# A change to a kernel

A Trainium2 kernel in Tile for eight cores. Each change is traced through the code before it is run; then its result is given, and at the end why.

## The inputs

From the reference program:

~~~python
kernel_name = 'mk_xattn_seq_d1_seqx_r2_5494d4'
~~~

The reference program's inputs, by name, type and shape, before any split over the cores:

~~~text
x: bfloat16 [8, 512, 512]
ctx_1024: bfloat16 [8, 120, 512]
L0_xattn_Wq: bfloat16 [512, 512]
L0_xattn_Wkv: bfloat16 [1024, 512]
L0_xattn_Wo: bfloat16 [512, 512]
L0_xattn_bo: bfloat16 [512]
L0_xattn_ln_q_g: bfloat16 [512]
L0_xattn_ln_q_b: bfloat16 [512]
L0_xattn_ln_kv_g: bfloat16 [512]
L0_xattn_ln_kv_b: bfloat16 [512]
L0_xattn_W1: bfloat16 [2048, 512]
L0_xattn_b1: bfloat16 [2048]
L0_xattn_W2: bfloat16 [512, 2048]
L0_xattn_b2: bfloat16 [512]
~~~

## The kernel

This version passes the check below.

~~~python
from concourse import mybir, bass
from concourse.libnrt import PhysicalAddress, get_dma_mask_from_physical, logical_to_physical_core_id
BF = mybir.dt.bfloat16
F32 = mybir.dt.float32
ALU = mybir.AluOpType
ACTF = mybir.ActivationFunctionType
AXX = mybir.AxisListType.X
AX = ("core_a", "core_b", "hbm")
D, H, HD, FF, NQ, NK = 512, 16, 32, 2048, 512, 120
EPS = 1e-5
SCALE = HD ** -0.5
def input_shard_spec():
    return {
        "x": (AX, None, None),
        "ctx_1024": (AX, None, None),
        "L0_xattn_Wkv": (AX, None),
        "L0_xattn_Wo": (AX, None),
        "L0_xattn_W1": (AX, None),
        "L0_xattn_W2": (None, AX),
    }
def kernel(tc, ins, outs):
    nc = tc.nc
    out = outs[0]
    W = {k[len("L0_xattn_"):]: v for k, v in ins.items() if k.startswith("L0_xattn_")}
    x_in, c_in = ins["x"], ins["ctx_1024"]
    groups = [list(range(8))]
    ET = mybir.EngineType
    with tc.sbuf_pool(name="sb", bufs=1) as p, tc.psum_pool(name="pS", bufs=3) as pS, \
            tc.psum_pool(name="pT", bufs=2) as pTp, tc.psum_pool(name="pG", bufs=3) as pG:
        def bank(pool, tag, dt=F32):
            return pool.tile([128, 512] if dt == F32 else [128, 1024], dt, name=tag, tag=tag)
        psS = lambda dt=F32: bank(pS, "psS", dt)
        psT = lambda dt=F32: bank(pTp, "psT", dt)
        psG = lambda dt=F32: bank(pG, "psG", dt)
        wq = p.tile([128, 4, 512], BF, name="wq")
        wkv = p.tile([128, 512], BF, name="wkv")
        wo = p.tile([64, 512], BF, name="wo")
        w1 = p.tile([128, 2, 512], BF, name="w1")
        w2 = p.tile([128, 4, 256], BF, name="w2")
        xs = p.tile([128, 4, 512], BF, name="xs")
        cs = p.tile([NK, 512], BF, name="cs")
        pr = [p.tile([8, 128], BF, name=f"pr{i}") for i in range(2)]
        pb = p.tile([16, 128], BF, name="pb")
        bo_b = p.tile([128, 512], BF, name="bo_b")
        b2_b = p.tile([128, 512], BF, name="b2_b")
        ident = p.tile([128, 128], BF, name="ident")
        mhalf = p.tile([128, 5], F32, name="mhalf")
        wkvt = p.tile([128, 4, 128], BF, name="wkvt")
        wot = p.tile([128, 4, 64], BF, name="wot")
        w1t = p.tile([128, 4, 256], BF, name="w1t")
        w2t = p.tile([128, 2, 512], BF, name="w2t")
        WQ = p.tile([128, 4, 4, 128], BF, name="WQ")
        WKV = p.tile([128, 8, 4, 128], BF, name="WKV")
        WO = p.tile([128, 8, 4, 64], BF, name="WO")
        W1 = p.tile([128, 8, 4, 256], BF, name="W1")
        W2 = p.tile([128, 8, 2, 512], BF, name="W2")
        gath = p.tile([128, 4, 8, 512], BF, name="gath")
        st = p.tile([128, 5, 6], F32, name="st")
        mv = p.tile([128, 5, 2], F32, name="mv")
        rs = p.tile([128, 5], F32, name="rs")
        xh = p.tile([128, 4, 512], BF, name="xh")
        ch = p.tile([NK, 512], BF, name="ch")
        prc = p.tile([128, 16], F32, name="prc")
        b1c = p.tile([128, 16], F32, name="b1c")
        xT = p.tile([128, 4, 512], BF, name="xT")
        cT = p.tile([128, 4, NK], BF, name="cT")
        qT = p.tile([128, 4, 512], BF, name="qT")
        kT = p.tile([128, 4, NK], BF, name="kT")
        v = p.tile([NK, 16, 33], BF, name="v")
        xb = p.tile([128, 4, 512], BF, name="xb")
        nmx = p.tile([128, 2, 2, 4, 4], BF, name="nmx")
        pT = p.tile([NK, 2, 16, 256], BF, name="pT")
        o = p.tile([128, 4, 512], BF, name="o")
        oT = p.tile([128, 4, 512], BF, name="oT")
        rden = p.tile([128, 4, 2, 8], F32, name="rden")
        x1 = p.tile([128, 4, 512], BF, name="x1")
        x1b = p.tile([128, 4, 512], BF, name="x1b")
        x1T = p.tile([128, 4, 512], BF, name="x1T")
        hT = p.tile([128, 16, 512], BF, name="hT")
        y = p.tile([128, 4, 512], BF, name="y")
        with tc.collective(replica_groups=groups, sems=10,
                           shared_outs=[t[:] for t in (WKV, WO, W1, W2, gath)]) as cc, \
                tc.manual_schedule(engines={ET.PE, ET.Activation, ET.DVE, ET.Pool}):
            wqv = W["Wq"][:, :].rearrange("(t p) c -> p t c", p=128)
            def par(eng, i, nm):
                eng.dma_start(out=pr[i // 2][4 * (i % 2):4 * (i % 2) + 4, :], in_=W[nm][:].rearrange("(a b) -> a b", b=128))
            nc.scalar.preload_act_table(ACTF.Exp)
            par(nc.gpsimd, 0, "ln_q_g")
            par(nc.gpsimd, 1, "ln_q_b")
            for t in range(2):
                nc.sync.dma_start(out=xs[:, t], in_=x_in[0, t * 128:(t + 1) * 128, :])
            nc.sync.dma_start(out=wkv[:], in_=W["Wkv"][:, :])
            nc.sync.dma_start(out=wq[:, 0:2], in_=wqv[:, 0:2])
            nc.sync.dma_start(out=cs[:], in_=c_in[0])
            nc.sync.dma_start(out=wq[:, 2:4], in_=wqv[:, 2:4])
            par(nc.sync, 2, "ln_kv_g")
            par(nc.sync, 3, "ln_kv_b")
            for t in range(2, 4):
                nc.sync.dma_start(out=xs[:, t], in_=x_in[0, t * 128:(t + 1) * 128, :])
            nc.gpsimd.memset(ident[:], 0.0)
            nc.gpsimd.affine_select(out=ident[:], in_=ident[:], compare_op=ALU.not_equal, fill=1.0, base=0,
                                    pattern=[[-1, 128]], channel_multiplier=1)
            nc.gpsimd.memset(mhalf[:], -0.5)
            nc.gpsimd.memset(v[:, :, 32:33], 1.0)
            def bcast(i, dst, src):
                inc = cc.remote_dma_broadcast_einops(
                    dst[:].rearrange("p r a b -> p r (a b)"), src[:].rearrange("p a b -> p (a b)"),
                    remote_sem=cc.sems[i], repeat="R p f -> S p R f")
                return lambda: cc.wait_inc(cc.sems[i], inc, acquire=[dst[:]])
            def stats(i, src, n):
                nc.vector.bn_stats(st[:n, i], src)
                nc.vector.bn_aggr(mv[:n, i], st[:n, i])
            def rstd(lo, hi, n):
                nc.gpsimd.tensor_scalar(rs[:n, lo:hi], mv[:n, lo:hi, 1], EPS, None, ALU.add)
                nc.gpsimd.tensor_tensor(rs[:n, lo:hi], rs[:n, lo:hi], mhalf[:n, lo:hi], ALU.pow)
            def norm(i, dst, src, n):
                nc.vector.tensor_scalar(dst, src, mv[:n, i, 0:1], rs[:n, i:i + 1], ALU.subtract, ALU.mult)
            def affine(eng, dst, src, g, b):
                if eng == "a":
                    nc.scalar.activation(dst, src, ACTF.Identity, bias=prc[:, b:b + 1], scale=prc[:, g:g + 1])
                else:
                    nc.vector.tensor_scalar(dst, src, prc[:, g:g + 1], prc[:, b:b + 1], ALU.mult, ALU.add)
            ps = psG(BF)
            for k in range(4):
                nc.tensor.transpose(ps[:, k * 128:(k + 1) * 128], wkv[:, k * 128:(k + 1) * 128], ident[:])
            nc.scalar.copy(wkvt[:].rearrange("p a b -> p (a b)"), ps[:, :512])
            def par_columns(i):
                ps = psT(BF)
                nc.tensor.transpose(ps[:, :8], pr[i][:], ident[:8, :8])
                nc.scalar.copy(prc[:, 8 * i:8 * i + 8], ps[:, :8])
            stats(0, xs[:, 0], 128)
            rstd(0, 1, 128)
            stats(1, xs[:, 1], 128)
            rstd(1, 2, 128)
            norm(0, xh[:, 0], xs[:, 0], 128)
            norm(1, xh[:, 1], xs[:, 1], 128)
            wait_kv = bcast(0, WKV, wkvt)
            stats(4, cs[:], NK)
            nc.gpsimd.dma_start(out=wo[:], in_=W["Wo"][:, :])
            nc.gpsimd.dma_start(out=w1[:], in_=W["W1"][:, :].rearrange("(t p) c -> p t c", p=128))
            rstd(4, 5, NK)
            nc.gpsimd.dma_start(out=w2[:], in_=W["W2"][:, :].rearrange("(t p) c -> p t c", p=128))
            nc.gpsimd.dma_start(out=pb[:], in_=W["b1"][:].rearrange("(a b) -> a b", b=128))
            def x_transposes(hf, pool, between):
                tl = [pool(BF) for _ in range(2)]
                for t in range(2):
                    if t:
                        between()
                    for k in range(4):
                        c0 = (k % 2) * 256 + t * 128
                        nc.tensor.transpose(tl[k // 2][:, c0:c0 + 128], xh[:, 2 * hf + t, k * 128:(k + 1) * 128], ident[:])
                return tl
            def x_evacuate(hf, tl, engs):
                for k in (0, 2, 1, 3):
                    affine(engs[k // 2], xT[:, k, hf * 256:(hf + 1) * 256], tl[k // 2][:, (k % 2) * 256:(k % 2 + 1) * 256],
                           k, 4 + k)
            def wq_transposes(m2, pool):
                ps = pool(BF)
                for mm in range(2):
                    for k in range(4):
                        nc.tensor.transpose(ps[:, (mm * 4 + k) * 128:(mm * 4 + k + 1) * 128],
                                            wq[:, 2 * m2 + mm, k * 128:(k + 1) * 128], ident[:])
                return WQ[:, 2 * m2:2 * m2 + 2], ps[:].rearrange("p (m k o) -> p m k o", m=2, k=4)
            dst, src = wq_transposes(0, psS)
            nc.scalar.copy(dst, src)
            tx = x_transposes(0, psS, lambda: par_columns(0))
            dst, src = wq_transposes(1, psG)
            x_evacuate(0, tx, "av")
            par_columns(1)
            norm(4, ch[:], cs[:], NK)
            nc.vector.tensor_copy(dst, src)
            def queries(hf, m2, eng, between=None):
                ps = psG()
                qs = slice(hf * 256, (hf + 1) * 256)
                for mm in range(2):
                    for k in (2, 3, 0, 1):
                        nc.tensor.matmul(ps[:, mm * 256:(mm + 1) * 256], lhsT=WQ[:, 2 * m2 + mm, k], rhs=xT[:, k, qs],
                                         start=k == 2, stop=k == 1)
                    if between and mm == 0:
                        between()
                dst, src = qT[:, 2 * m2:2 * m2 + 2, qs], ps[:].rearrange("p (m q) -> p m q", m=2)
                if eng == "a":
                    nc.scalar.mul(dst, src, SCALE)
                else:
                    nc.vector.tensor_scalar(dst, src, SCALE, None, ALU.mult)
            def keys(m2):
                ps = psT()
                for mm in range(2):
                    for k in range(4):
                        nc.tensor.matmul(ps[:, mm * 128:mm * 128 + NK], lhsT=WKV[:, 2 * m2 + mm, k], rhs=cT[:, k],
                                         start=k == 0, stop=k == 3)
                nc.scalar.copy(kT[:, 2 * m2:2 * m2 + 2], ps[:, :256].rearrange("p (m n) -> p m n", m=2)[:, :, :NK])
            def vals():
                ps = psG()
                for k in range(4):
                    nc.tensor.matmul(ps[:NK, :], lhsT=cT[:, k], rhs=WKV[:, 4:8, k], start=k == 0, stop=k == 3)
                nc.scalar.copy(v[:, :, :32], ps[:NK, :].rearrange("p (h d) -> p h d", h=16))
            def shard_wo():
                ps = psG(BF)
                for k in range(4):
                    nc.tensor.transpose(ps[:, k * 64:(k + 1) * 64], wo[:, k * 128:(k + 1) * 128], ident[:64, :64])
                nc.scalar.copy(wot[:].rearrange("p a b -> p (a b)"), ps[:, :256])
                return bcast(1, WO, wot)
            def shard_w1():
                ps = psG(BF)
                for k in range(4):
                    for t in range(2):
                        nc.tensor.transpose(ps[:, k * 256 + t * 128:k * 256 + (t + 1) * 128],
                                            w1[:, t, k * 128:(k + 1) * 128], ident[:])
                nc.scalar.copy(w1t[:].rearrange("p a b -> p (a b)"), ps[:])
                return bcast(2, W1, w1t)
            def shard_w2():
                ps = psG(BF)
                for f in range(2):
                    for t in range(4):
                        nc.tensor.transpose(ps[:, f * 512 + t * 128:f * 512 + (t + 1) * 128],
                                            w2[:, t, f * 128:(f + 1) * 128], ident[:])
                nc.vector.tensor_copy(w2t[:].rearrange("p a b -> p (a b)"), ps[:])
                return bcast(3, W2, w2t)
            def context():
                tl = [psT(BF), psG(BF)]
                for k in range(4):
                    nc.tensor.transpose(tl[k // 2][:, (k % 2) * 128:(k % 2) * 128 + NK], ch[:, k * 128:(k + 1) * 128],
                                        ident[:NK, :NK])
                for k in (0, 2, 1, 3):
                    affine("av"[k // 2], cT[:, k], tl[k // 2][:, (k % 2) * 128:(k % 2) * 128 + NK], 8 + k, 12 + k)
            queries(0, 0, "a", context)
            queries(0, 1, "a")
            stats(2, xs[:, 2], 128)
            rstd(2, 3, 128)
            stats(3, xs[:, 3], 128)
            rstd(3, 4, 128)
            wait_kv()
            keys(0)
            wait_o = shard_wo()
            wait_1 = shard_w1()
            nc.gpsimd.dma_start(out=bo_b[:], in_=W["bo"][:].partition_broadcast(128))
            nc.gpsimd.dma_start(out=b2_b[:], in_=W["b2"][:].partition_broadcast(128))
            pairs = [(hf, mp, jp) for hf in range(2) for mp in range(2) for jp in range(2)]
            def scores(i):
                hf, mp, jp = pairs[i]
                tl = [psS().rearrange("p (m t n) -> p m t n", m=2, t=2) for _ in range(2)]
                for mm in range(2):
                    for t in range(2):
                        q0 = hf * 256 + t * 128
                        for jj in range(2):
                            j = 2 * jp + jj
                            r = slice(32 * j, 32 * j + 32)
                            nc.tensor.matmul(tl[jj][:, mm, t, :NK], lhsT=qT[r, 2 * mp + mm, q0:q0 + 128],
                                             rhs=kT[r, 2 * mp + mm], start=True, stop=True)
                for jj in range(2):
                    nc.vector.tensor_reduce(nmx[:, hf, mp, 2 * jp + jj], tl[jj][:, :, :, :NK], axis=AXX, op=ALU.max,
                                            negate=True)
            def weights(i):
                hf, mp, jp = pairs[i]
                tl = [psT().rearrange("p (m q) -> p m q", m=2) for _ in range(2)]
                for mm in range(2):
                    for jj in range(2):
                        j = 2 * jp + jj
                        r = slice(32 * j, 32 * j + 32)
                        nc.tensor.matmul(tl[jj][:NK, mm], lhsT=kT[r, 2 * mp + mm],
                                         rhs=qT[r, 2 * mp + mm, hf * 256:(hf + 1) * 256], start=mm == 0, stop=False)
                for jj in range(2):
                    j = 2 * jp + jj
                    for c in range(4):
                        nc.tensor.matmul(tl[jj][:NK, c // 2, (c % 2) * 128:(c % 2 + 1) * 128],
                                         lhsT=nmx[:, hf, mp, j, c:c + 1].to_broadcast([128, NK]), rhs=ident[:],
                                         start=False, stop=c == 3)
                    h = 8 * mp + j
                    nc.scalar.activation(pT[:, hf, h:h + 5:4], tl[jj][:NK], ACTF.Exp)
            def values(hf, mp, pool=psG):
                pvs = []
                for t in range(2):
                    ps = pool()
                    pv = ps[:, :264].rearrange("p (h d) -> p h d", h=8)
                    pvs.append(pv)
                    for i in range(8):
                        nc.tensor.matmul(pv[:, i], lhsT=pT[:, hf, 8 * mp + i, t * 128:(t + 1) * 128], rhs=v[:, 8 * mp + i],
                                         start=True, stop=True)
                for t in range(2):
                    nc.vector.reciprocal(rden[:, 2 * hf + t, mp], pvs[t][:, :, 32])
                for t in range(2):
                    tt = 2 * hf + t
                    nc.vector.tensor_tensor(o[:, tt, mp * 256:(mp + 1) * 256].rearrange("p (h d) -> p h d", h=8),
                                            pvs[t][:, :, :32], rden[:, tt, mp].unsqueeze(2).to_broadcast([128, 8, 32]),
                                            ALU.mult)
            def o_transpose(t):
                pt = psG(BF)
                for k in range(4):
                    nc.tensor.transpose(pt[:, k * 128:(k + 1) * 128], o[:, t, k * 128:(k + 1) * 128], ident[:])
                nc.scalar.copy(oT[:, :, t * 128:(t + 1) * 128], pt[:, :512].rearrange("p (k q) -> p k q", k=4))
            def project(t):
                ps = psG()
                for m in range(4):
                    nc.tensor.matmul(ps[:], lhsT=oT[:, m, t * 128:(t + 1) * 128], rhs=WO[:, :, m], start=m == 0, stop=m == 3)
                nc.vector.tensor_tensor(x1[:, t], ps[:], xb[:, t], ALU.add)
                nc.gpsimd.tensor_tensor(x1b[:, t], x1[:, t], b2_b[:], ALU.add)
            def x1_transpose(t, eng):
                pt = psG(BF)
                for k in range(4):
                    nc.tensor.transpose(pt[:, k * 128:(k + 1) * 128], x1[:, t, k * 128:(k + 1) * 128], ident[:])
                dst, src = x1T[:, :, t * 128:(t + 1) * 128], pt[:, :512].rearrange("p (k q) -> p k q", k=4)
                if eng == "a":
                    nc.scalar.copy(dst, src)
                else:
                    nc.vector.tensor_copy(dst, src)
            norm(2, xh[:, 2], xs[:, 2], 128)
            scores(0)
            norm(3, xh[:, 3], xs[:, 3], 128)
            keys(1)
            def second():
                scores(1)
                weights(0)
            x_evacuate(1, x_transposes(1, psG, second), "av")
            for t in range(4):
                nc.gpsimd.tensor_tensor(xb[:, t], xs[:, t], bo_b[:], ALU.add)
            vals()
            scores(2)
            weights(1)
            queries(1, 0, "a")
            scores(3)
            weights(2)
            wait_2 = shard_w2()
            ps = psG(BF)
            nc.tensor.transpose(ps[:, :16], pb[:], ident[:16, :16])
            nc.scalar.copy(b1c[:], ps[:, :16])
            values(0, 0)
            scores(4)
            weights(3)
            queries(1, 1, "a")
            scores(5)
            weights(4)
            values(0, 1)
            scores(6)
            weights(5)
            o_transpose(0)
            o_transpose(1)
            scores(7)
            weights(6)
            wait_o()
            project(0)
            project(1)
            x1_transpose(0, "v")
            weights(7)
            nc.scalar.preload_act_table(ACTF.Silu)
            x1_transpose(1, "v")
            values(1, 0, psS)
            def ffn1(qs, f2):
                w = qs.stop - qs.start
                ps = psS()
                for ff in range(2):
                    for k in range(4):
                        nc.tensor.matmul(ps[:, ff * 256:ff * 256 + w], lhsT=W1[:, f2, k, ff * 128:(ff + 1) * 128],
                                         rhs=x1T[:, k, qs], start=k == 0, stop=k == 3)
                for ff in range(2):
                    f = 2 * f2 + ff
                    nc.scalar.activation(hT[:, f, qs], ps[:, ff * 256:ff * 256 + w], ACTF.Silu, bias=b1c[:, f:f + 1])
            def send(t, cols, parts):
                for arm in tc.SwitchCoreId([ET.Pool, ET.SP], n=512):
                    r = arm.logical % 8
                    base = arm.logical - r
                    phys = lambda k: logical_to_physical_core_id(base + k, arm.node_id_4)
                    me = arm.pa
                    rows = slice(t * 128, (t + 1) * 128)
                    if r == 0:
                        nc.sync.dma_start(out=out[0, rows, cols], in_=y[:, t, cols])
                    for i, lo, hi in parts:
                        sem = cc.sems[4 + i]
                        if lo <= r < hi:
                            tp = PhysicalAddress.from_phys(phys(0), arm.node_id_4)
                            cc.remote_dma(gath[:, t, r, cols], y[:, t, cols], remote_sem=sem, pid=tp.pnc,
                                          routing_id=tp.rid, dma_engine_mask=get_dma_mask_from_physical(me.phys, tp.phys))
                        elif r == 0:
                            n = sum(bin(get_dma_mask_from_physical(phys(k), me.phys)).count("1") for k in range(lo, hi))
                            cc.wait_inc(sem, n, acquire=[gath[:, t, lo:hi, cols]])
                            nc.sync.dma_start(out=out[lo:hi, rows, cols].rearrange("b p c -> p b c"),
                                              in_=gath[:, t, lo:hi, cols])
            def ffn2(t, cols, parts):
                ps = psT()
                w = cols.stop - cols.start
                for f in range(16):
                    nc.tensor.matmul(ps[:, :w], lhsT=hT[:, f, t * 128:(t + 1) * 128], rhs=W2[:, f // 2, f % 2, cols],
                                     start=f == 0, stop=f == 15)
                nc.vector.tensor_tensor(y[:, t, cols], ps[:, :w], x1b[:, t, cols], ALU.add)
                send(t, cols, parts)
            wait_1()
            first = slice(0, 256)
            ffn1(first, 0)
            values(1, 1)
            ffn1(first, 1)
            o_transpose(2)
            o_transpose(3)
            ffn1(first, 2)
            project(2)
            ffn1(first, 3)
            project(3)
            ffn1(first, 4)
            x1_transpose(2, "v")
            ffn1(first, 5)
            x1_transpose(3, "v")
            for f2 in range(6, 8):
                ffn1(first, f2)
            wait_2()
            full = slice(0, 512)
            ffn2(0, full, [(0, 1, 8)])
            ffn2(1, full, [(1, 1, 8)])
            for f2 in range(8):
                ffn1(slice(256, 384), f2)
            ffn2(2, full, [(2, 1, 8)])
            for f2 in range(8):
                ffn1(slice(384, 512), f2)
            ffn2(3, slice(0, 256), [(3, 1, 8)])
            ffn2(3, slice(256, 512), [(4, 1, 4), (5, 4, 8)])
~~~

## The check

Each version is built for the chip and then run in the instruction-level simulator with its race detector on. The run must end, and the outputs must be finite and agree with the reference within bounds. A version can fail by a data race, a semaphore race, a deadlock, NaN or inf, wrong values, a read of memory that it has not written, or a refusal by the build. The simulator fills memory that was never written with NaN and refuses most reads of bytes that still belong to an earlier tile. Tile gives a tile its slot at its first write; tiles of one tag take their slots in the order in which the code first writes them, while other ready work may be reordered; a deadlock over slots is found when the kernel is built. The race detector takes semaphore waits and drains, with what follows from them, as order. Queue order serves between TensorE's matmuls and transposes, except in the row-tile case below; on another engine it does not order a compute instruction's write after an earlier compute instruction's read, whatever the distance. It also counts as data races, when nothing orders them, two engines on one PSUM bank and 32-partition quadrant, reads included; two matmuls from different row tiles of one tiling mode into one bank and quadrant; and two Pool instructions in which different Q7 cores both read or both write the same 16 partitions, the cores being counted from each operand's start partition. A wait on an engine's compute instruction covers its earlier compute instructions. Most reads of SBUF or PSUM bytes last written under another tensor's name are refused, padding included.

## Change 1, to the kernel above

~~~diff
--- before.py
+++ after.py
@@ -68,7 +68,9 @@
         kT = p.tile([128, 4, NK], BF, name="kT")
         v = p.tile([NK, 16, 33], BF, name="v")
         xb = p.tile([128, 4, 512], BF, name="xb")
-        nmx = p.tile([128, 2, 2, 4, 4], BF, name="nmx")
+        nmx = p.tile([128, 8, 4, 32], BF, name="nmx")
+        nmT = p.tile([128, 8, 128], BF, name="nmT")
+        pick = p.tile([128, 4], BF, name="pick")
         pT = p.tile([NK, 2, 16, 256], BF, name="pT")
         o = p.tile([128, 4, 512], BF, name="o")
         oT = p.tile([128, 4, 512], BF, name="oT")
@@ -100,6 +102,7 @@
             nc.gpsimd.memset(ident[:], 0.0)
             nc.gpsimd.affine_select(out=ident[:], in_=ident[:], compare_op=ALU.not_equal, fill=1.0, base=0,
                                     pattern=[[-1, 128]], channel_multiplier=1)
+            nc.vector.memset(nmx[:], 0.0)
             nc.gpsimd.memset(mhalf[:], -0.5)
             nc.gpsimd.memset(v[:, :, 32:33], 1.0)
             def bcast(i, dst, src):
@@ -139,6 +142,7 @@
             nc.gpsimd.dma_start(out=wo[:], in_=W["Wo"][:, :])
             nc.gpsimd.dma_start(out=w1[:], in_=W["W1"][:, :].rearrange("(t p) c -> p t c", p=128))
             rstd(4, 5, NK)
+            nc.gpsimd.dma_start(out=bo_b[:], in_=W["bo"][:].partition_broadcast(128))
             nc.gpsimd.dma_start(out=w2[:], in_=W["W2"][:, :].rearrange("(t p) c -> p t c", p=128))
             nc.gpsimd.dma_start(out=pb[:], in_=W["b1"][:].rearrange("(a b) -> a b", b=128))
             def x_transposes(hf, pool, between):
@@ -169,16 +173,20 @@
             par_columns(1)
             norm(4, ch[:], cs[:], NK)
             nc.vector.tensor_copy(dst, src)
-            def queries(hf, m2, eng, between=None):
+            def queries(hf, m2, eng, between=None, half=None):
                 ps = psG()
                 qs = slice(hf * 256, (hf + 1) * 256)
                 for mm in range(2):
+                    if half is not None and mm != half:
+                        continue
                     for k in (2, 3, 0, 1):
                         nc.tensor.matmul(ps[:, mm * 256:(mm + 1) * 256], lhsT=WQ[:, 2 * m2 + mm, k], rhs=xT[:, k, qs],
                                          start=k == 2, stop=k == 1)
                     if between and mm == 0:
                         between()
                 dst, src = qT[:, 2 * m2:2 * m2 + 2, qs], ps[:].rearrange("p (m q) -> p m q", m=2)
+                if half is not None:
+                    dst, src = dst[:, half], src[:, half]
                 if eng == "a":
                     nc.scalar.mul(dst, src, SCALE)
                 else:
@@ -190,9 +198,11 @@
                         nc.tensor.matmul(ps[:, mm * 128:mm * 128 + NK], lhsT=WKV[:, 2 * m2 + mm, k], rhs=cT[:, k],
                                          start=k == 0, stop=k == 3)
                 nc.scalar.copy(kT[:, 2 * m2:2 * m2 + 2], ps[:, :256].rearrange("p (m n) -> p m n", m=2)[:, :, :NK])
-            def vals():
+            def vals(between):
                 ps = psG()
                 for k in range(4):
+                    if k == 2:
+                        between()
                     nc.tensor.matmul(ps[:NK, :], lhsT=cT[:, k], rhs=WKV[:, 4:8, k], start=k == 0, stop=k == 3)
                 nc.scalar.copy(v[:, :, :32], ps[:NK, :].rearrange("p (h d) -> p h d", h=16))
             def shard_wo():
@@ -226,6 +236,7 @@
                     affine("av"[k // 2], cT[:, k], tl[k // 2][:, (k % 2) * 128:(k % 2) * 128 + NK], 8 + k, 12 + k)
             queries(0, 0, "a", context)
             queries(0, 1, "a")
+            nc.vector.tensor_reduce(pick[:], ident[:].rearrange("p (j c) -> p c j", j=4)[:, :4, :], axis=AXX, op=ALU.max)
             stats(2, xs[:, 2], 128)
             rstd(2, 3, 128)
             stats(3, xs[:, 3], 128)
@@ -234,8 +245,6 @@
             keys(0)
             wait_o = shard_wo()
             wait_1 = shard_w1()
-            nc.gpsimd.dma_start(out=bo_b[:], in_=W["bo"][:].partition_broadcast(128))
-            nc.gpsimd.dma_start(out=b2_b[:], in_=W["b2"][:].partition_broadcast(128))
             pairs = [(hf, mp, jp) for hf in range(2) for mp in range(2) for jp in range(2)]
             def scores(i):
                 hf, mp, jp = pairs[i]
@@ -249,7 +258,7 @@
                             nc.tensor.matmul(tl[jj][:, mm, t, :NK], lhsT=qT[r, 2 * mp + mm, q0:q0 + 128],
                                              rhs=kT[r, 2 * mp + mm], start=True, stop=True)
                 for jj in range(2):
-                    nc.vector.tensor_reduce(nmx[:, hf, mp, 2 * jp + jj], tl[jj][:, :, :, :NK], axis=AXX, op=ALU.max,
+                    nc.vector.tensor_reduce(nmx[:, i, 2 * jp + jj, :4], tl[jj][:, :, :, :NK], axis=AXX, op=ALU.max,
                                             negate=True)
             def weights(i):
                 hf, mp, jp = pairs[i]
@@ -260,14 +269,22 @@
                         r = slice(32 * j, 32 * j + 32)
                         nc.tensor.matmul(tl[jj][:NK, mm], lhsT=kT[r, 2 * mp + mm],
                                          rhs=qT[r, 2 * mp + mm, hf * 256:(hf + 1) * 256], start=mm == 0, stop=False)
+                for c in range(4):
+                    for jj in range(2):
+                        j = 2 * jp + jj
+                        r = slice(32 * j, 32 * j + 32)
+                        nc.tensor.matmul(tl[jj][:NK, c // 2, (c % 2) * 128:(c % 2 + 1) * 128],
+                                         lhsT=pick[r, c:c + 1].to_broadcast([32, NK]), rhs=nmT[r, i],
+                                         start=False, stop=c == 3)
                 for jj in range(2):
-                    j = 2 * jp + jj
-                    for c in range(4):
-                        nc.tensor.matmul(tl[jj][:NK, c // 2, (c % 2) * 128:(c % 2 + 1) * 128],
-                                         lhsT=nmx[:, hf, mp, j, c:c + 1].to_broadcast([128, NK]), rhs=ident[:],
-                                         start=False, stop=c == 3)
-                    h = 8 * mp + j
+                    h = 8 * mp + 2 * jp + jj
                     nc.scalar.activation(pT[:, hf, h:h + 5:4], tl[jj][:NK], ACTF.Exp)
+            def maxima(i):
+                jp = pairs[i][2]
+                r = slice(64 * jp, 64 * jp + 64)
+                ps = psG(BF)
+                nc.tensor.transpose(ps[:, :128], nmx[:, i].rearrange("p j c -> p (j c)"), ident[:])
+                nc.vector.tensor_copy(nmT[r, i], ps[r, :128])
             def values(hf, mp, pool=psG):
                 pvs = []
                 for t in range(2):
@@ -294,7 +311,6 @@
                 for m in range(4):
                     nc.tensor.matmul(ps[:], lhsT=oT[:, m, t * 128:(t + 1) * 128], rhs=WO[:, :, m], start=m == 0, stop=m == 3)
                 nc.vector.tensor_tensor(x1[:, t], ps[:], xb[:, t], ALU.add)
-                nc.gpsimd.tensor_tensor(x1b[:, t], x1[:, t], b2_b[:], ALU.add)
             def x1_transpose(t, eng):
                 pt = psG(BF)
                 for k in range(4):
@@ -304,47 +320,60 @@
                     nc.scalar.copy(dst, src)
                 else:
                     nc.vector.tensor_copy(dst, src)
+            def residual(t):
+                nc.gpsimd.tensor_tensor(xb[:, t], xs[:, t], bo_b[:], ALU.add)
             norm(2, xh[:, 2], xs[:, 2], 128)
             scores(0)
             norm(3, xh[:, 3], xs[:, 3], 128)
-            keys(1)
+            residual(0)
             def second():
+                keys(1)
                 scores(1)
+                vals(lambda: maxima(0))
                 weights(0)
             x_evacuate(1, x_transposes(1, psG, second), "av")
-            for t in range(4):
-                nc.gpsimd.tensor_tensor(xb[:, t], xs[:, t], bo_b[:], ALU.add)
-            vals()
+            residual(1)
+            wait_2 = shard_w2()
+            maxima(1)
             scores(2)
             weights(1)
             queries(1, 0, "a")
+            maxima(2)
             scores(3)
             weights(2)
-            wait_2 = shard_w2()
             ps = psG(BF)
             nc.tensor.transpose(ps[:, :16], pb[:], ident[:16, :16])
             nc.scalar.copy(b1c[:], ps[:, :16])
             values(0, 0)
+            queries(1, 1, "a", half=0)
+            maxima(3)
             scores(4)
             weights(3)
-            queries(1, 1, "a")
+            queries(1, 1, "a", half=1)
+            maxima(4)
             scores(5)
             weights(4)
             values(0, 1)
+            maxima(5)
             scores(6)
             weights(5)
             o_transpose(0)
             o_transpose(1)
+            maxima(6)
             scores(7)
             weights(6)
+            nc.gpsimd.dma_start(out=b2_b[:], in_=W["b2"][:].partition_broadcast(128))
             wait_o()
             project(0)
+            maxima(7)
             project(1)
             x1_transpose(0, "v")
             weights(7)
             nc.scalar.preload_act_table(ACTF.Silu)
             x1_transpose(1, "v")
             values(1, 0, psS)
+            residual(2)
+            residual(3)
             def ffn1(qs, f2):
                 w = qs.stop - qs.start
                 ps = psS()
@@ -383,10 +412,14 @@
                                      start=f == 0, stop=f == 15)
                 nc.vector.tensor_tensor(y[:, t, cols], ps[:, :w], x1b[:, t, cols], ALU.add)
                 send(t, cols, parts)
+            def bias2(t):
+                nc.gpsimd.tensor_tensor(x1b[:, t], x1[:, t], b2_b[:], ALU.add)
             wait_1()
             first = slice(0, 256)
             ffn1(first, 0)
             values(1, 1)
+            bias2(0)
+            bias2(1)
             ffn1(first, 1)
             o_transpose(2)
             o_transpose(3)
@@ -394,6 +427,8 @@
             project(2)
             ffn1(first, 3)
             project(3)
+            bias2(2)
+            bias2(3)
             ffn1(first, 4)
             x1_transpose(2, "v")
             ffn1(first, 5)
~~~

### Trace

1. The diff, in order.
   - Tiles: `nmx` becomes `[128, 8, 4, 32]`; `nmT` `[128, 8, 128]` and `pick` `[128, 4]` are new, all BF.
   - `nc.vector.memset(nmx[:], 0.0)` is added.
   - The `bo_b` load moves up on the Pool queue.
   - `queries` gains `half`, which computes and evacuates one `mm` only (tag psG).
   - `vals` gains `between`, called at `k == 2` while its psG bank is open.
   - `pick` is reduced from `ident` on DVE; the early `bo_b` and `b2_b` loads go.
   - `scores` writes `nmx[:, i, j, :4]`.
   - `weights` subtracts the maxima with K=32 matmuls of `pick[r]` and `nmT[r, i]`, `c` outermost.
   - `maxima(i)` is new: one psG bank, a transpose, and a DVE copy into `nmT`.
   - `project` loses the `x1b` add, which becomes `bias2`; the `xb` adds become `residual(t)`.
   - The main sequence is reordered: `keys(1)` and `vals(lambda: maxima(0))` move into `second`, `shard_w2` moves up, the `b2_b` load moves down.

2. Space. `nmx` goes from 128 to 2048 bytes per partition (8*4*32*2); `nmT` adds 2048 and `pick` 8. All tiles come to roughly 184 KiB per partition with the new ones. The Trainium skill's SBUF page gives about 208 KiB usable, so this closes.

3. `pick`. `ident` viewed as `p (j c) -> p c j` with j=4 has c of 32; `[:4]` keeps c = 0..3. The maximum over j is 1 where p mod 32 == c. For row tile 32j, `pick[r, c:c+1]` broadcast to 120 columns selects partition 32j+c, so the product adds `nmT[32j+c, i, q]` to every output row n. The operand is written on DVE before the first `weights`. Closed.

4. Does `nmT` hold the right maxima? `nmx[:, i]` flattened `(j c)` puts head j, entry c in column 32j+c. The transpose puts that on partition 32j+c, column q. `tensor_reduce` yields entries c = 2*mm+t, and `weights` adds to `[c // 2, (c % 2) * 128 ...]`, that is mm and t. For i=0, jp=0, rows 0..63 are copied and j=0,1 read them. For i=1, jp=1, rows 64..127 serve j=2,3. For i=7, jp=1 again. Unwritten columns of `nmx` are zeros from the memset, so the transpose meets no NaN. Values and indices close.

5. Row tiles in `weights`. Bank `tl[jj]` takes `kT[r]` matmuls from row tile 32j, then `pick[r]` matmuls from the same 32j; the other jj has another bank. No bank is written from two row tiles within one call. `start` on mm=0 clears the bits of the whole 2 KiB bank over the quadrants of 120 partitions, mm=1 overwrites with bits clear, and the c matmuls accumulate. Both operands of each new matmul start on the same partition 32j. Closed.

6. `maxima` operands: the transpose output is BF into a BF bank, 128 columns. DVE reads `ps[r, :128]` from PSUM at partition 0 or 64 and writes SBUF at the same partition; BF reads from PSUM are allowed. Closed.

7. psG slots, since `maxima` adds a psG user in new places. The pool is `tc.psum_pool(name="pG", bufs=3)`, all under tag "psG". The call is `x_evacuate(1, x_transposes(1, psG, second), "av")`.
   - `tl = [pool(BF) for _ in range(2)]`. At t=0 the loop runs k=0..3; k=0,1 write `tl[0]`, k=2,3 write `tl[1]`. Both take slots: two of three held.
   - At t=1 `between()` runs `second` before the t=1 transposes. `keys(1)` uses psT, `scores(1)` uses psS.
   - `vals(...)`: its `ps = psG()` is first written at k=0. Three of three held.
   - At k=2 `between()` runs `maxima(0)`, whose `ps = psG(BF)` is first written by its transpose: a fourth live psG tile.

8. Can any of the three slots be free by then? `tl[0]` and `tl[1]` still await the t=1 transposes, which come after `second` returns, and are read only afterwards by `x_evacuate`. The `vals` bank awaits its k=2 and k=3 matmuls and then `nc.scalar.copy(v[:, :, :32], ...)`; both matmuls come after `maxima(0)` in the code. So every release needs TensorE work placed behind the `maxima(0)` transpose, and that transpose needs a release.

9. Might reordering rescue it? The k=2,3 matmuls of `vals` have ready inputs (`cT`, `WKV`), and issuing them first would free a slot. But the kernel runs under `tc.manual_schedule(engines={ET.PE, ET.Activation, ET.DVE, ET.Pool})`, and PE is among the named engines, so TensorE instructions are taken as placed in the written order. How `manual_schedule` is implemented is not printed; its name and engine set point to written order. On that reading the cycle is closed: transpose waits for slot, slot waits for matmuls or transposes behind it.

10. Did the earlier version have this nesting? Its `second` held `scores(1)` (psS) and `weights(0)` (psT), so only the two `tl` banks of psG were open. `queries(0, 0, "a", context)` holds one psG and `context` takes one more, with the `wq_transposes(1, psG)` bank released by an earlier DVE copy: three at most. The fourth is new.

11. Other psG places. `maxima(1)` and later calls stand alone, after earlier banks have all their PE writes. `values(0, 0)` holds two banks that only DVE must finish; the following `queries(1, 1, "a", half=0)` takes the third, and `maxima(3)` waits for reads whose PE inputs are already queued. These close. `keys(1)` in psT finishes its writes before `weights(0)`, so its slot frees through ACT.

12. Reordered residual work. `residual(0)` and `(1)` precede `project(0)` and `(1)`; `residual(2)` and `(3)` precede `project(2)` and `(3)`. `bo_b` is loaded before all of them, `b2_b` before `bias2(0)`. All `bias2` calls precede `ffn2`. The halves of `queries(1, 1)` write disjoint `qT` slices: mm=2 before `scores(6)`, which reads 2*mp+mm = 2,3, and mm=3 also before it. `scores(4)` and `scores(5)` have mp=0 and need only the `queries(1, 0)` part. Closed.

13. Weighing. The arithmetic, row tiles, dtypes and loads close. The one fault is the fourth psG tile opened by `maxima(0)` inside `vals` inside `x_transposes(1, psG, second)`, with three slots whose releases all lie behind it on TensorE. It does not depend on timing, and would be met at build as a deadlock over slots. The remaining doubt is whether the scheduler may move the ready `vals` matmuls ahead despite the manual schedule.

Verdict before the run: it deadlocks (chance of passing: 8 in 100).

### Result

The version deadlocked.

~~~text
concourse.bass_interp.DeadlockException: Deadlock detected!
Tile psG_361 (needed by I-362, InstMatmult from kernel.py::286) is waiting for a slot of tag 'psG' (without tag= or offset=, a tile's tag is its name) of pool 'pG' (bufs=3); all of that tag's slots are held by psG_330, psG_331, psG_358.
If the tiles on a line above must be live at the same time, raise bufs= for their tag or give some of them another tag.
Core 0, ins I-363, InstTensorCopy from kernel.py::287 deadlocked waiting for instruction I-362, InstMatmult from kernel.py::286 to complete in instruction I-363
Core 0, ins I-364, InstMatmult from kernel.py::206 deadlocked waiting for instruction I-362, InstMatmult from kernel.py::286 to start in instruction I-364
Core 0, ins I-365, InstMatmult from kernel.py::206 deadlocked waiting for instruction I-364, InstMatmult from kernel.py::206 to start in instruction I-365
Core 0, ins I-366, InstTensorCopy from kernel.py::207 deadlocked waiting for instruction I-365, InstMatmult from kernel.py::206 to complete in instruction I-366
Core 0, ins I-369, InstMatmult from kernel.py::270 deadlocked waiting for instruction I-365, InstMatmult from kernel.py::206 to start in instruction I-369
Core 0, ins I-370, InstMatmult from kernel.py::270 deadlocked waiting for instruction I-369, InstMatmult from kernel.py::270 to start in instruction I-370
Core 0, ins I-371, InstMatmult from kernel.py::270 deadlocked waiting for instruction I-370, InstMatmult from kernel.py::270 to start in instruction I-371
Core 0, ins I-372, InstMatmult from kernel.py::270 deadlocked waiting for instruction I-370, InstMatmult from concourse/kernel
~~~

## Trying a fix

Steps 7 and 8 found this fault: `psG_361`, first written by I-362, is the `maxima(0)` bank; `psG_330` and `psG_331` are `tl`, and `psG_358` is the `vals` bank, whose next matmul I-364 waits for I-362. Here `maxima(0)` needs a bank outside `pG`; `psT` keeps the nesting.

~~~diff
--- before.py
+++ after.py
@@ -280,8 +280,8 @@
                     h = 8 * mp + 2 * jp + jj
                     nc.scalar.activation(pT[:, hf, h:h + 5:4], tl[jj][:NK], ACTF.Exp)
-            def maxima(i):
+            def maxima(i, pool=psG):
                 jp = pairs[i][2]
                 r = slice(64 * jp, 64 * jp + 64)
-                ps = psG(BF)
+                ps = pool(BF)
                 nc.tensor.transpose(ps[:, :128], nmx[:, i].rearrange("p j c -> p (j c)"), ident[:])
                 nc.vector.tensor_copy(nmT[r, i], ps[r, :128])
@@ -330,5 +330,5 @@
                 keys(1)
                 scores(1)
-                vals(lambda: maxima(0))
+                vals(lambda: maxima(0, psT))
                 weights(0)
             x_evacuate(1, x_transposes(1, psG, second), "av")
~~~

At `maxima(0)` the two `psT` slots hold at most the `keys(1)` bank, complete on TensorE and freed by its ACT copy. The transpose then takes a slot, and its DVE copy frees it before `weights(0)` needs both. `pG` stays at three live banks, and no PSUM is added. Later `maxima` calls stand outside open `psG` banks. The risk left is a race or a wrong value in the reordered part that the deadlock hid; the trace found none. Chance of passing: 88 in 100.

The patched version passed the check.

The run confirms that the slot cycle is gone, and the check found no second fault behind it; the patched version was not run on a chip. The patch cures the fault for the check and keeps `maxima(0)` inside `vals`. It gives up some `psT` room: `weights(0)` needs both slots, so its first matmul into the second bank can wait for the DVE copy in `maxima(0)`. Nowhere else does the printed code call `maxima` inside open `psG` banks.

## Why change 1 failed

The rule is that a tile waits at its first write until its tag has a free slot; it comes from the check's text and the message. A wait whose releases all lie behind it on an engine held to written order never ends. Before the change `second` opened no `psG` tile: `scores(1)` used `psS` and `weights(0)` used `psT`, so only the two `tl` banks were open there.

On a chip. The build stops while the instructions are being ordered, so no program exists and nothing reaches a chip.

The trace in hindsight. Steps 7 and 8 decided it, and the slots that the message lists match their count. Step 9 rested on a reading of `manual_schedule`, whose code is not printed; the message settles that doubt, since it shows the `vals` matmul waiting for the transpose to start. Step 13 left the same doubt open, and it closes the same way. The patched version passed, which agrees with steps 3 to 6 and 10 to 12 on the rest of the change.

To carry over. When a callback is moved inside a function that already holds open tiles of a pool, count the live tiles of that tag through every nesting level. Where they outnumber the slots, check that at least one of the earlier tiles can be released without any work that waits for the new tile's first write, be it by the order of an engine or by data.
